# A change to a kernel

A Trainium2 kernel in raw Bass. Each change is traced through the code before it is run; then its result is given, and at the end why.

## The inputs

The reference program's inputs, by name, type and shape:

~~~text
L0_attn_x: float32 [1, 2048, 128]
L0_attn_kernel: float32 [3, 16, 128, 64]
L0_attn_WO: float32 [1, 1024, 128]
L0_ffn_W1: float32 [512, 128]
L0_ffn_b1: float32 [512]
L0_ffn_W2: float32 [128, 512]
L0_ffn_b2: float32 [128]
L1_attn_qkv_w: float32 [3072, 128]
L1_attn_out_w: float32 [128, 1024]
L1_attn_bias_p: float32 [16, 1, 1]
L1_attn_bias_a: float32 [16, 1, 1]
L1_attn_rope_freqs: float32 [32]
L1_ffn_Wr: float32 [128, 8]
L1_ffn_br: float32 [8]
L1_ffn_ln_g: float32 [128]
L1_ffn_ln_b: float32 [128]
L1_ffn_W1: float32 [8, 128, 512]
L1_ffn_b1: float32 [8, 512]
L1_ffn_W2: float32 [8, 512, 128]
L1_ffn_b2: float32 [8, 128]
~~~

## The kernel

This version passes the check below. Parts that the changes do not touch are left out, as marked.

~~~python
import concourse.bass as bass
from concourse import mybir
from contextlib import ExitStack
F32 = mybir.dt.float32
F16 = mybir.dt.float16
BF16 = mybir.dt.bfloat16
ALU = mybir.AluOpType
ACT = mybir.ActivationFunctionType
AX = mybir.AxisListType
P = 128
D = 128
S = 2048
H = 16
DH = 64
NT = S // P
QC = 512
NC = S // QC
NCH = H * NC
NS = NT // 2
FF = 512
FT = FF // P
NE = 8
LN_EPS = 1e-05
PEAK_MIN = 1e-15
MAXROW = P
RING = 6
LAG = 2
ROUND = 12582912.0
LINE = 2 * S
SEGS = P // H
SEG = LINE // SEGS
BW = S - P + S - QC + QC
AHEAD = 2
NJ = 8
ROW_STEP, OUT_STEPS = 5, (3, 7)
class Memory:
    def __init__(self, nc, ctx):
        self.nc, self.ctx = nc, ctx
    def sb(self, name, shape, dt=F32):
        return self.ctx.enter_context(self.nc.sbuf_tensor(name, shape, dt))
    def ps(self, name, shape, dt=F32):
        return self.ctx.enter_context(self.nc.psum_tensor(name, shape, dt))
    def sem(self, name):
        return self.ctx.enter_context(self.nc.semaphore(name))
def flat(ap):
    return ap.rearrange("p a b -> p (a b)")
def constants_stage(nc, k, x):
    with ExitStack() as ctx:
        m = Memory(nc, ctx)
        zeroed, made, loaded = m.sem("c_zeroed"), m.sem("c_made"), m.sem("c_loaded")
        block = ctx.enter_context(nc.Block())
        @block.sync
        def _(sp):
            sp.dma_start(k.x[:, :, :], x.rearrange("a (t p) m -> p (a t) m", p=P)).then_inc(loaded, 16)
            sp.wait_ge(loaded, 16)
        @block.gpsimd
        def _(pool):
            nc.gpsimd.memset(k.ident[:, :], 0.0).then_inc(zeroed, 1)
            nc.gpsimd.memset(k.ones[:, :], 1.0)
            pool.wait_ge(zeroed, 1)
            nc.gpsimd.affine_select(out=k.ident[:, :], in_=k.ident[:, :], compare_op=ALU.not_equal, fill=1.0,
                                    base=0, pattern=[[-1, P]], channel_multiplier=1).then_inc(made, 1)
            pool.wait_ge(made, 1)
            nc.gpsimd.tensor_copy(k.ident16[:, :], k.ident[:, :])
def layernorm_stage(nc, k, tag, src, dst, dstT, affine=None):
    with ExitStack() as ctx:
# ... lines 67 to 75 left out
        def _(ve):
            for t in range(NT):
                nc.vector.bn_stats(stats[:, t, :], src[:, t, :]).then_inc(stats_done, 1)
            for t in range(NT):
                ve.wait_ge(stats_done, t + 1)
                nc.vector.bn_aggr(mv[:, t, :], stats[:, t, :]).then_inc(mv_done, 1)
            ve.wait_ge(mv_done, NT)
            nc.vector.tensor_scalar(std[:, :], mv[:, :, 1], LN_EPS, None, ALU.add).then_inc(var_done, 1)
            ve.wait_ge(std_done, 1)
            nc.vector.reciprocal(rstd[:, :], std[:, :]).then_inc(rstd_done, 1)
            ve.wait_ge(rstd_done, 1)
            if affine is not None:
                ve.wait_ge(affine[2], 32)
            for t in range(NT):
                ins = nc.vector.tensor_scalar(dst[:, t, :], src[:, t, :], mv[:, t, 0:1], rstd[:, t:t + 1],
                                              ALU.subtract, ALU.mult)
                if affine is None:
                    ins.then_inc(tile_done, 1)
                else:
                    gain, shift, _ = affine
                    ins.then_inc(scaled, 1)
                    ve.wait_ge(scaled, 2 * t + 1)
                    nc.vector.tensor_tensor(dst[:, t, :], dst[:, t, :], gain, ALU.mult).then_inc(scaled, 1)
                    ve.wait_ge(scaled, 2 * t + 2)
                    nc.vector.tensor_tensor(dst[:, t, :], dst[:, t, :], shift, ALU.add).then_inc(tile_done, 1)
        @block.tensor
        def _(pe):
            for t in range(NT):
                pe.wait_ge(tile_done, t + 1)
                nc.tensor.transpose(tp[:, t // 4, t % 4, :], dst[:, t, :], k.ident[:, :]).then_inc(turned, 1)
        @block.scalar
        def _(act):
            act.wait_ge(var_done, 1)
            nc.scalar.activation(std[:, :], std[:, :], ACT.Sqrt).then_inc(std_done, 1)
            for g in range(4):
                act.wait_ge(turned, 4 * g + 4)
                nc.scalar.activation(dstT[:, 4 * g * P:4 * (g + 1) * P], flat(tp[:, g, :, :]), ACT.Copy)\
                   .then_inc(copied, 1)
def ternary_ffn_stage(nc, k, t_in, gate, w0, w0_loaded):
    with ExitStack() as ctx:
# ... lines 116 to 118 left out
        NW = 3 * H * DH // P
        NG = (NW + H) // 4
# ... lines 121 to 129 left out
        raw = room[:, FT * S:FT * S + NW * D].rearrange("p (t m) -> p t m", m=D)
        out2 = room[:, FT * S + NW * D:FT * S + NW * D + 2 * H * DH].rearrange("p (h a d) -> p h a d", h=H, a=2)
        pos = k.room[:, 2 * S:3 * S].bitcast(mybir.dt.int32)
        ang, turns = flat(k.acc[:, :, :]), flat(gate[:, :, :])
# ... lines 134 to 144 left out
        loaded, mags, summed, scaled = m.sem("tf_loaded"), m.sem("tf_mags"), m.sem("tf_summed"), m.sem("tf_scaled")
# ... lines 146 to 149 left out
        def _(sp):
            sp.dma_start(w[:, 0, :].rearrange("p (j m) -> p j m", m=D),
                         W1.rearrange("(j p) m -> p j m", p=P)).then_inc(loaded, 16)
            sp.dma_start(w[:, 1, :], W2).then_inc(loaded, 16)
            sp.dma_start(bias1[:, :], b1.rearrange("(j p) -> p j", p=P),
                         allow_slow_non_contiguous=True).then_inc(loaded, 16)
            sp.dma_start(bias2[:, :], b2.rearrange("(a d) -> a d", a=1)).then_inc(loaded, 16)
            for q in range(P // 32):
                sp.dma_start(freq[32 * q:32 * q + 32, :], t_in["L1_attn_rope_freqs"].rearrange("(d a) -> d a", a=1),
                             allow_slow_non_contiguous=True).then_inc(freq_loaded, 16)
            for dst, src in ((k.slope, t_in["L1_attn_bias_p"]), (k.rate, t_in["L1_attn_bias_a"])):
                sp.dma_start(dst[:, :], bass.AP(src.tensor, src.offset, [[1, H], [0, P // H], [1, 1]]),
                             allow_slow_non_contiguous=True).then_inc(slopes_loaded, 16)
            sp.dma_start(raw[:, :, :], Wqkv.rearrange("(t p) m -> p t m", p=P)).then_inc(raw_loaded, 16)
            for half in range(2):
                sp.dma_start(out2[:, :, half, :], Wo.rearrange("m (h d) -> m h d", h=H)).then_inc(out_loaded, 16)
        @block.gpsimd
        def _(pool):
            nc.gpsimd.iota(pos, pattern=[[1, S]], base=0, channel_multiplier=0).then_inc(positions, 1)
            nc.gpsimd.iota(placei[:, :], pattern=[[1, 1]], base=0, channel_multiplier=1).then_inc(positions, 1)
            nc.gpsimd.iota(linei[:, :], pattern=[[1, SEG]], base=-(S - 1), channel_multiplier=0).then_inc(positions, 1)
        @block.scalar
        def _(act):
            act.wait_ge(loaded, 64)
            for i in range(2):
                nc.scalar.activation(mag[:, i, :], w[:, i, :], ACT.Abs).then_inc(mags, 1)
            for i in range(2):
                act.wait_ge(turned, i + 1)
                nc.scalar.activation(wT[:, i, :], ps[:, 1 + i, :], ACT.Copy).then_inc(copied, 1)
            for j in range(FT):
                for c in range(NC):
                    n = NC * j + c
                    act.wait_ge(up, n + 1)
                    nc.scalar.activation(hT[:, j, c * QC:(c + 1) * QC], ps[:, n % 4, :], ACT.Gelu,
                                         bias=bias1[:, j:j + 1]).then_inc(act_done, 1)
            act.wait_ge(lined, 1)
            nc.scalar.activation(k.line[:, :], k.line[:, :], ACT.Abs).then_inc(logged, 1)
            act.wait_ge(logged, 1)
            nc.scalar.activation(k.line[:, :], k.line[:, :], ACT.Ln, scale=k.rate[:, 0:1], bias=k.ones[:, 0:1])\
               .then_inc(logged, 1)
            for g in range(NG):
                act.wait_ge(w_turned, g + 1)
                n = 4 * g
                if n < NW:
                    i, at = n // 8, (n % 8) * P
                    dst = k.w1[:, i, at:at + 4 * P]
                else:
                    dst = flat(k.wo1[:, n - NW:n - NW + 4, :])
                nc.scalar.activation(dst, ps[:, g % 4, :], ACT.Copy).then_inc(w_copied, 1)
            for i in range(2):
                act.wait_ge(reduced, i + 1)
                nc.scalar.activation(k.table[:, i, :], k.table[:, i, :], ACT.Sin).then_inc(sines, 1)
            for g in range(NT // 4):
                act.wait_ge(down, g + 1)
                nc.scalar.activation(flat(gate[:, 4 * g:4 * g + 4, :]), ps[:, 4 + g, :], ACT.Silu).then_inc(gated, 1)
        @block.vector
        def _(ve):
# ... lines 207 to 213 left out
            for i in range(2):
                link(nc.vector.reduce_sum(part[:, i:i + 1], mag[:, i, :], AX.X))
            ve.wait_ge(summed, 1)
            link(nc.vector.tensor_scalar(scale[:, :], ps[:, 0, 0:2], 1.0 / (FF * D), 1e-08, ALU.mult, ALU.max))
            link(nc.vector.tensor_scalar(above[:, :], scale[:, :], 0.5, None, ALU.mult))
            link(nc.vector.tensor_scalar(below[:, :], scale[:, :], -0.5, None, ALU.mult))
            for i in range(2):
# ... lines 221 to 223 left out
                link(nc.vector.tensor_tensor(t[:, i, :], t[:, i, :], w[:, i, :], ALU.subtract))
                nc.vector.tensor_tensor(t[:, i, :], t[:, i, :], w[:, i, :], ALU.add).then_inc(scaled, 1)
            ve.wait_ge(slopes_loaded, 32)
            link(nc.vector.tensor_scalar(k.rate[:, :], k.rate[:, :], 0.01, None, ALU.max))
# ... lines 228 to 235 left out
            link(nc.vector.tensor_copy(k.line[:, :], linei[:, :]))
            nc.vector.tensor_scalar(k.line[:, :], k.line[:, :], place[:, 0:1], None, ALU.add).then_inc(lined, 1)
            ve.wait_ge(w0_loaded, 80)
            peak_of_weights(nc, ve, link, w0, 3, hi[:, 0:3], lo[:, 0:3], k.amax[:, 0:3])
# ... lines 240 to 242 left out
            for i in range(2):
# ... lines 244 to 249 left out
                if i == 0:
                    link(nc.vector.tensor_scalar(r, r, HALF_PI, None, ALU.add))
                nc.vector.tensor_scalar(r, r, PI_INSIDE, -PI_INSIDE, ALU.min, ALU.max).then_inc(reduced, 1)
            ve.wait_ge(raw_loaded, 16)
            peak_of_weights(nc, ve, link, raw.rearrange("p (i t) m -> p i (t m)", i=3), 3, hi[:, 3:6], lo[:, 3:6],
                            k.amax[:, 3:6])
        @block.tensor
        def _(pe):
            pe.wait_ge(chain, 2)
            nc.tensor.matmul(ps[:, 0, 0:2], k.ones[:, 0:P], part[:, :], start=True, stop=True).then_inc(summed, 1)
            for i in range(2):
                pe.wait_ge(scaled, i + 1)
                for j in range(FT):
                    last = nc.tensor.transpose(ps[:, 1 + i, j * P:(j + 1) * P], t[:, i, j * P:(j + 1) * P],
                                               k.ident[:, :])
                last.then_inc(turned, 1)
            pe.wait_ge(copied, 2)
            for j in range(FT):
                for c in range(NC):
                    n = NC * j + c
                    if n >= 4:
                        pe.wait_ge(act_done, n - 3)
                    nc.tensor.matmul(ps[:, n % 4, :], wT[:, 0, j * P:(j + 1) * P], k.xnT[:, c * QC:(c + 1) * QC],
                                     start=True, stop=True).then_inc(up, 1)
            pe.wait_ge(act_done, FT * NC)
            pe.wait_ge(raw_loaded, 16)
            pe.wait_ge(out_loaded, 32)
            for g in range(NG):
                if g >= 4:
                    pe.wait_ge(w_copied, g - 3)
                for q in range(4):
                    n = 4 * g + q
                    src = raw[:, n, :] if n < NW else out2[:, n - NW, :, :].rearrange("p a d -> p (a d)")
                    last = nc.tensor.transpose(ps[:, g % 4, q * P:(q + 1) * P], src, k.ident[:, :])
                last.then_inc(w_turned, 1)
            for q in range(NT):
                o = ps[:, 4 + q // 4, (q % 4) * P:(q % 4 + 1) * P]
                for j in range(FT):
                    nc.tensor.matmul(o, hT[:, j, q * P:(q + 1) * P], wT[:, 1, j * P:(j + 1) * P],
                                     start=(j == 0), stop=False)
                last = nc.tensor.matmul(o, k.ones[0:1, 0:P], bias2[:, :], start=False, stop=True)
                if q % 4 == 3:
                    last.then_inc(down, 1)
def peak_of_weights(nc, ve, link, w, n, hi, lo, amax):
    for i in range(n):
# ... lines 295 to 300 left out
        def _(sp):
            for i in range(3):
                sp.dma_start(w[:, i, :].rearrange("p (h d) -> p h d", h=H),
                             W[i].rearrange("h m d -> m h d")).then_inc(loaded, 16)
            for half in range(2):
                sp.dma_start(k.wo[half * DH:(half + 1) * DH, :, :],
                             Wo[0].rearrange("(d h) m -> d h m", h=H)).then_inc(loaded, 16)
TWO_PI_PARTS = (6.28125, 2029.0 / 2**20, 2 * 3.141592653589793 - 6.28125 - 2029.0 / 2**20)
HALF_PI = 1.5707963267948966
PI_INSIDE = 3.1415925
def qkv_stage(nc, k, layer, w, rope=None):
    rotate = rope is not None
    with ExitStack() as ctx:
# ... lines 314 to 319 left out
        NB = 4
# ... lines 321 to 329 left out
        NV = NT
# ... lines 331 to 333 left out
        def _(sp):
            if layer == 0:
                sp.wait_ge(line_done, 1)
                sp.dma_start(k.bias_line.rearrange("h (s i) -> (h s) i", i=SEG), k.line[:, :]).then_inc(line_stored, 16)
            for n in range(2 * (H // 2)):
                pr, i = divmod(n, 2)
                sp.wait_ge(high, NV + 2 * n + 2)
                sp.wait_ge(low, NV + 2 * n + 2)
                sp.dma_start(k.qk_high[i, pr], oh[:, n % 2, :]).then_inc(stored[n % 2], 16)
                sp.dma_start(k.qk_low[i, pr], ol[:, n % 2, :]).then_inc(stored[n % 2], 16)
            for b in range(2):
                sp.wait_ge(stored[b], 32 * (H // 2))
            if layer == 0:
                sp.wait_ge(line_stored, 16)
        @block.vector
        def _(ve):
# ... lines 350 to 387 left out
            for j, (pr, i, half) in enumerate(pairs):
# ... lines 389 to 406 left out
                ve.wait_ge(high, n + 1)
                sl = slice(half * 1024, (half + 1) * 1024)
                nc.vector.tensor_tensor(ol[:, b, sl], ps[:, n % NB, :], oh[:, b, sl], ALU.subtract).then_inc(low, 1)
                if j in (4, 8, 12):
# ... lines 411 to 416 left out
        def _(act):
            for n in range(NV):
                act.wait_ge(job, n + 1)
                nc.scalar.activation(k.va[:, n, 0:512], ps[:, n % NB, 0:512], ACT.Copy).then_inc(high, 1)
            for j, (pr, i, half) in enumerate(pairs):
                n = NV + j
                b = (j // 2) % 2
                if j // 2 >= 2:
                    act.wait_ge(stored[b], 32 * (j // 4))
                if rotate:
                    act.wait_ge(rot, j + 1)
                    src = t1[:, j % 3, :]
                else:
                    act.wait_ge(job, n + 1)
                    src = ps[:, n % NB, :]
                nc.scalar.activation(oh[:, b, half * 1024:(half + 1) * 1024], src, ACT.Copy).then_inc(high, 1)
        @block.gpsimd
        def _(pool):
            if rotate:
                nc.gpsimd.tensor_copy(flat(k.wo[:, :, :]), flat(k.wo1[:, :, :]))
                for j in range(len(pairs)):
                    pool.wait_ge(prod, 2 * j + 2)
                    nc.gpsimd.tensor_tensor(t1[:, j % 3, :], t1[:, j % 3, :], t2[:, j % 3, :], ALU.add)\
                      .then_inc(rot, 1)
            else:
                pool.wait_ge(sloped, 1)
                nc.gpsimd.tensor_scalar(k.line[:, :], k.line[:, :], k.slope[:, 0:1], None, ALU.mult).then_inc(line_done, 1)
        @block.tensor
        def _(pe):
            if layer == 0:
                nc.tensor.transpose(ps[0:6, 0, 0:P], k.amax[:, :], k.ident[:, :]).then_inc(turned, 1)
                pe.wait_ge(scaled, 1)
                nc.tensor.matmul(ps[:, 1, 0:6], k.ones[0:6, 0:P], diag[:, :], start=True, stop=True).then_inc(peaked, 1)
                pe.wait_ge(wready, 1)
            for n in range(NV):
                if n >= NB:
                    pe.wait_ge(low, n - NB + 1)
                    pe.wait_ge(high, n - NB + 1)
                for c in range(2):
                    last = nc.tensor.matmul(ps[:, n % NB, c * 512:(c + 1) * 512], k.xnT[:, n * P:(n + 1) * P],
                                            w[:, 2, c * 512:(c + 1) * 512], start=True, stop=True)
                last.then_inc(job, 1)
            pe.wait_ge(wready, 2 if rotate else 3)
            for j, (pr, i, half) in enumerate(pairs):
                if rotate:
                    if j == 0:
                        pe.wait_ge(low, NV)
                        pe.wait_ge(high, NV)
                    if j >= 2:
                        pe.wait_ge(prod, 2 * (j - 1))
                    for c in range(2):
                        q0 = half * 1024 + c * 512
                        for u, mat in enumerate((w, wsw)):
                            last = nc.tensor.matmul(ps[:, 2 * (j % 2) + u, c * 512:(c + 1) * 512],
                                                    mat[:, i, pr * P:(pr + 1) * P], k.xnT[:, q0:q0 + 512],
                                                    start=True, stop=True)
                    last.then_inc(job, 1)
                    continue
                n = NV + j
                pe.wait_ge(low, n - NB + 1)
                pe.wait_ge(high, n - NB + 1)
                for c in range(2):
                    q0 = half * 1024 + c * 512
                    last = nc.tensor.matmul(ps[:, n % NB, c * 512:(c + 1) * 512], w[:, i, pr * P:(pr + 1) * P],
                                            k.xnT[:, q0:q0 + 512], start=True, stop=True)
                last.then_inc(job, 1)
def attention_stage(nc, k, layer, bias=False):
    with ExitStack() as ctx:
        m = Memory(nc, ctx)
        g = f"a{layer}_"
        qh, ql = m.sb(g + "qh", [P, 2 * S], F16), m.sb(g + "ql", [P, 2 * S], F16)
        kh, kl = m.sb(g + "kh", [P, 2 * S], F16), m.sb(g + "kl", [P, 2 * S], F16)
        lower = m.sb(g + "lower", [P, P], F16)
        rows = m.sb(g + "rows", [P, 2, QC], F16)
        m4w = m.sb(g + "m4w", [P, 4, P], F16)
        mx, m4 = m.sb(g + "mx", [P, 4, 2]), m.sb(g + "m4", [P, 4])
        rs = m.sb(g + "rs", [P, 2, 2])
        total = m.sb(g + "total", [P, 2, 2 * QC])
        osb = m.sb(g + "osb", [P, QC])
        prob = k.room[:, :].rearrange("p (r w) -> p r w", r=RING)
        st = m.ps(g + "st", [P, 2, 2 * QC])
        jb = m.ps(g + "jb", [P, 2 * QC])
        ov = m.ps(g + "ov", [P, QC])
        xb = m.ps(g + "xb", [P, QC])
        if bias:
            tab = m.sb(g + "tab", [P, 2, BW])
            junk = m.sb(g + "junk", [P, 2 * QC], BF16)
        ones_set, loaded = m.sem(g + "ones_set"), m.sem(g + "loaded")
        max_ready, max_done = m.sem(g + "max_ready"), m.sem(g + "max_done")
        merged, m4_done = m.sem(g + "merged"), m.sem(g + "m4_done")
        row_ready, row_done = m.sem(g + "row_ready"), m.sem(g + "row_done")
        st_ready, exp_done, added = m.sem(g + "st_ready"), m.sem(g + "exp_done"), m.sem(g + "added")
        zeroed, summed, folded = m.sem(g + "zeroed"), m.sem(g + "summed"), m.sem(g + "folded")
        pv_done, ov_saved = m.sem(g + "pv_done"), m.sem(g + "ov_saved")
        proj_ready, proj_done, rs_done = m.sem(g + "proj_ready"), m.sem(g + "proj_done"), m.sem(g + "rs_done")
        st_read = added if bias else exp_done
        loads = 8 + (1 if bias else 0)
        pool_adds = NS - 1
        block = ctx.enter_context(nc.Block())
        def summed_by(step):
            n, s = divmod(step, NS)
            return pool_adds * n + min(max(1, s), pool_adds)
        @block.sync
        def _(sp):
            for h in range(H):
                if h >= 1:
                    sp.wait_ge(loaded, 16 * loads * h)
                if h >= 2:
                    sp.wait_ge(st_read, NS * NC * (h - 1))
                at = slice((h % 2) * S, (h % 2 + 1) * S)
                pr, half = h // 2, slice((h % 2) * DH, (h % 2 + 1) * DH)
                for low in (slice(0, DH), slice(DH, P)):
                    sp.dma_start(qh[low, at], k.qk_high[0, pr][half, :]).then_inc(loaded, 16)
                    sp.dma_start(kh[low, at], k.qk_high[1, pr][half, :]).then_inc(loaded, 16)
                    sp.dma_start(ql[low, at], k.qk_low[0, pr][half, :]).then_inc(loaded, 16)
                    sp.dma_start(kl[low, at], k.qk_low[1, pr][half, :]).then_inc(loaded, 16)
                if bias:
                    sp.dma_start(tab[:, h % 2, :], k.bias_rows(h)).then_inc(loaded, 16)
        @block.tensor
        def _(pe):
            def maxima(n, j):
                if j == 0 and n % NC == 0:
                    pe.wait_ge(loaded, 16 * loads * (n // NC + 1))
                if NJ * n + j >= 1:
                    pe.wait_ge(max_done, NJ * n + j)
                base = (n // NC % 2) * S
                q0 = base + (n % NC) * QC + (j // 2) * P
                k0 = base + (j % 2) * 2 * QC
                nc.tensor.matmul(jb[:, 0:QC], qh[0:DH, q0:q0 + P], kh[0:DH, k0:k0 + QC], start=True, stop=True)
                nc.tensor.matmul(jb[:, QC:2 * QC], qh[DH:P, q0:q0 + P], kh[DH:P, k0 + QC:k0 + 2 * QC],
                                 start=True, stop=True).then_inc(max_ready, 1)
            def row(n):
                pe.wait_ge(m4_done, n + 1)
                if n >= 2:
                    pe.wait_ge(proj_done, 2 * (n - 2) + 1)
                for t in range(4):
                    last = nc.tensor.matmul(xb[:, t * P:(t + 1) * P], m4w[:, t, :], k.ident16[:, :],
                                            start=True, stop=True)
                last.then_inc(row_ready, 1)
            def scores(n, s):
                step = NS * n + s
                base = (n // NC % 2) * S
                q0 = base + (n % NC) * QC
                if s == 0:
                    pe.wait_ge(row_done, n + 1)
                if step >= 2:
                    pe.wait_ge(st_read, step - 1)
                for r, (keys, queries) in enumerate(((kh, qh), (kh, ql), (kl, qh), (lower, rows))):
                    for t in range(2):
                        half = slice(t * DH, (t + 1) * DH)
                        k0 = base + (2 * s + t) * P
                        w = lower[half, :] if r == 3 else keys[half, k0:k0 + P]
                        x = rows[half, n % 2, :] if r == 3 else queries[half, q0:q0 + QC]
                        last = nc.tensor.matmul(st[:, step % 2, t * QC:(t + 1) * QC], w, x,
                                                start=(r == 0), stop=(r == 3))
                last.then_inc(st_ready, 1)
            def values(n, s):
                step = NS * n + s
                pe.wait_ge(exp_done, step + 1)
                if s == 0 and n >= 1:
                    pe.wait_ge(ov_saved, n)
                h = n // NC
                for t in range(2):
                    last = nc.tensor.matmul(ov[t * DH:(t + 1) * DH, :], k.va[:, 2 * s + t, h * DH:(h + 1) * DH],
                                            prob[:, step % RING, t * QC:(t + 1) * QC],
                                            start=(s == 0), stop=(s == NS - 1))
                last.then_inc(pv_done, 1)
            def project(n, e):
                if e == 0:
                    pe.wait_ge(ov_saved, n + 1)
                    pe.wait_ge(folded, n + 1)
                    pe.wait_ge(row_done, n + 1)
                    if n >= 1:
                        pe.wait_ge(proj_done, 2 * n)
                else:
                    pe.wait_ge(row_done, min(n + 3, NCH))
                    pe.wait_ge(proj_done, 2 * n + 1)
                for t in range(2):
                    q = (2 * e + t) * P
                    nc.tensor.matmul(xb[:, 2 * P + t:2 * P + t + 1], total[:, n % 2, q:q + P], k.ones[:, 0:1],
                                     start=(t == 0), stop=True, skip_group_check=True)
                for t in range(2):
                    q = (2 * e + t) * P
                    last = nc.tensor.matmul(xb[:, t * P:(t + 1) * P], osb[:, q:q + P], k.wo[:, n // NC, :],
                                            start=False, stop=True, skip_group_check=True)
                last.then_inc(proj_ready, 1)
            pe.wait_ge(ones_set, 2)
            for j in range(NJ):
                maxima(0, j)
            row(0)
            for j in range(NJ):
                maxima(1, j)
            def ahead(n, s):
                if n + AHEAD < NCH:
                    maxima(n + AHEAD, s)
            def between(n, s):
                if s == ROW_STEP and n + 1 < NCH:
                    row(n + 1)
                if s in OUT_STEPS and n >= 1:
                    project(n - 1, OUT_STEPS.index(s))
            if bias:
                scores(0, 0)
            for n in range(NCH):
                for s in range(NS):
                    step = NS * n + s
                    if bias:
                        if step + 1 < NCH * NS:
                            scores(*divmod(step + 1, NS))
                        ahead(n, s)
                        between(n, s)
                    elif s % 2 == 0:
                        ahead(n, s)
                        scores(n, s)
                        scores(n, s + 1)
                        ahead(n, s + 1)
                        between(n, s + 1)
                    if s % 2 == 0 and step >= LAG:
                        values(*divmod(step - LAG, NS))
                        values(*divmod(step - LAG + 1, NS))
            for s in range(NS - LAG, NS):
                values(NCH - 1, s)
            for e in range(2):
                project(NCH - 1, e)
        @block.scalar
        def _(act):
            def divide_maxima(n):
                act.wait_ge(merged, n + 1)
                if n >= 1:
                    act.wait_ge(row_ready, n)
                nc.scalar.activation(m4w[:, :, 0:DH + 1:DH], m4[:, :].unsqueeze(2).broadcast_to([P, 4, 2]), ACT.Copy,
                                     scale=1.0 / MAXROW).then_inc(m4_done, 1)
            def row(n):
                act.wait_ge(row_ready, n + 1)
                nc.scalar.activation(rows[:, n % 2, :], xb[:, :], ACT.Copy).then_inc(row_done, 1)
            def exponent(n, s):
                step = NS * n + s
                r = step % RING
                if bias:
                    act.wait_ge(added, step + 1)
                    nc.scalar.activation(prob[:, r, :], prob[:, r, :], ACT.Exp, scale=k.sscale[:, layer:layer + 1])\
                       .then_inc(exp_done, 1)
                else:
                    act.wait_ge(st_ready, step + 1)
                    if step >= RING:
                        act.wait_ge(pv_done, step - RING + 1)
                        act.wait_ge(summed, summed_by(step - RING))
                    nc.scalar.activation(prob[:, r, :], st[:, step % 2, :], ACT.Exp, scale=k.sscale[:, layer:layer + 1])\
                       .then_inc(exp_done, 1)
            def copy_out(n):
                act.wait_ge(pv_done, NS * (n + 1))
                if n >= 1:
                    act.wait_ge(proj_ready, 2 * n)
                nc.scalar.activation(osb[:, :], ov[:, :], ACT.Copy).then_inc(ov_saved, 1)
            act.wait_ge(ones_set, 2)
            divide_maxima(0)
            row(0)
            for n in range(NCH):
                for s in range(NS):
                    exponent(n, s)
                    if s == (0 if bias else 1) and n >= 1:
                        copy_out(n - 1)
                    if s == 2 and n + 1 < NCH:
                        divide_maxima(n + 1)
                    if s == ROW_STEP and n + 1 < NCH:
                        row(n + 1)
            copy_out(NCH - 1)
        @block.vector
        def _(ve):
            def maxima(n, j):
                ve.wait_ge(max_ready, NJ * n + j + 1)
                if bias:
                    c0 = 2 * QC + (n % NC) * QC + (j // 2) * P - (j % 2) * 2 * QC
                    nc.vector.tensor_tensor_reduce(
                        out=junk[:, :], in0=jb[:, :], in1=tab[:, n // NC % 2, c0:c0 + 2 * QC][:, ::-1], scale=1.0,
                        scalar=-3.0e38, op0=ALU.add, op1=ALU.max, accum_out=mx[:, j // 2, j % 2:j % 2 + 1])\
                      .then_inc(max_done, 1)
                else:
                    nc.vector.reduce_max(mx[:, j // 2, j % 2:j % 2 + 1], jb[:, :], AX.X).then_inc(max_done, 1)
            def merge(n):
                ve.wait_ge(max_done, NJ * n + NJ)
                if n >= 1:
                    ve.wait_ge(m4_done, n)
                nc.vector.tensor_reduce(m4[:, :], mx[:, :, :], AX.X, ALU.max).then_inc(merged, 1)
                ve.wait_ge(merged, n + 1)
            def add_bias(n, s):
                step = NS * n + s
                ve.wait_ge(st_ready, step + 1)
                if step >= RING:
                    ve.wait_ge(pv_done, step - RING + 1)
                    ve.wait_ge(summed, summed_by(step - RING))
                c0 = S - QC + 2 * s * P - (n % NC) * QC
                first = tab[:, n // NC % 2, c0:c0 + QC]
                window = bass.AP(first.tensor, first.offset, [first.ap[0], [P, 2], [1, QC]])
                p = prob[:, step % RING, :].rearrange("p (t q) -> p t q", t=2)
                x = st[:, step % 2, :].rearrange("p (t q) -> p t q", t=2)
                nc.vector.tensor_tensor(p[:, :, ::-1], x[:, :, ::-1], window, ALU.add).then_inc(added, 1)
            def invert(n, e):
                ve.wait_ge(proj_ready, 2 * n + e + 1)
                nc.vector.reciprocal(rs[:, e, :], xb[:, 2 * P:2 * P + 2]).then_inc(rs_done, 1)
            def accumulate(n, e):
                ve.wait_ge(rs_done, 2 * n + e + 1)
                for t in range(2):
                    a = k.acc[:, (n % NC) * 4 + 2 * e + t, :]
                    last = nc.vector.scalar_tensor_tensor(a, xb[:, t * P:(t + 1) * P], rs[:, e, t:t + 1], a,
                                                          ALU.mult, ALU.add)
                last.then_inc(proj_done, 1)
            ve.wait_ge(ones_set, 2)
            for j in range(NJ):
                maxima(0, j)
            merge(0)
            for j in range(NJ):
                maxima(1, j)
            for n in range(NCH):
                if n + 1 < NCH:
                    merge(n + 1)
                for s in range(NS):
                    if bias:
                        add_bias(n, s)
                    if n + AHEAD < NCH:
                        maxima(n + AHEAD, s)
                    if s in OUT_STEPS and n >= 1:
                        invert(n - 1, OUT_STEPS.index(s))
                        accumulate(n - 1, OUT_STEPS.index(s))
            for e in range(2):
                invert(NCH - 1, e)
                accumulate(NCH - 1, e)
        @block.gpsimd
        def _(pool):
            pieces = (flat(m4w[:, :, :]), lower[:, :], flat(k.acc[:, :, :]))
            for piece in pieces:
                nc.gpsimd.memset(piece, 0.0).then_inc(zeroed, 1)
            pool.wait_ge(zeroed, len(pieces))
            nc.gpsimd.memset(lower[0:1, :], -float(MAXROW)).then_inc(ones_set, 1)
            nc.gpsimd.memset(lower[DH:DH + 1, :], -float(MAXROW)).then_inc(ones_set, 1)
            for n in range(NCH):
                t = total[:, n % 2, :]
                if n >= 2:
                    pool.wait_ge(proj_ready, 2 * (n - 1))
                for s in range(1, pool_adds + 1):
                    step = NS * n + s
                    pool.wait_ge(exp_done, step + 1)
                    first = prob[:, (step - 1) % RING, :] if s == 1 else t
                    if s >= 2:
                        pool.wait_ge(summed, pool_adds * n + s - 1)
                    nc.gpsimd.tensor_tensor(t, first, prob[:, step % RING, :], ALU.add).then_inc(summed, 1)
                pool.wait_ge(summed, pool_adds * (n + 1))
                nc.gpsimd.tensor_tensor(t[:, 0:QC], t[:, 0:QC], t[:, QC:2 * QC], ALU.add).then_inc(folded, 1)
def combine_stage(nc, k, layer, gate, out=None):
    with ExitStack() as ctx:
        m = Memory(nc, ctx)
        prod, summed, stored = m.sem(f"m{layer}_prod"), m.sem(f"m{layer}_sum"), m.sem(f"m{layer}_stored")
        block = ctx.enter_context(nc.Block())
        @block.vector
        def _(ve):
            for t in range(NT):
                nc.vector.tensor_tensor(k.acc[:, t, :], k.acc[:, t, :], gate[:, t, :], ALU.mult).then_inc(prod, 1)
            for t in range(NT):
                ve.wait_ge(prod, t + 1)
                nc.vector.tensor_tensor(k.x[:, t, :], k.x[:, t, :], k.acc[:, t, :], ALU.add).then_inc(summed, 1)
        if out is not None:
            @block.sync
            def _(sp):
                o = out.rearrange("a (t p) m -> p (a t) m", p=P)
                for q in range(4):
                    sp.wait_ge(summed, 4 * q + 4)
                    sp.dma_start(o[:, 4 * q:4 * q + 4, :], k.x[:, 4 * q:4 * q + 4, :]).then_inc(stored, 16)
                sp.wait_ge(stored, 64)
def experts_stage(nc, k, t):
    with ExitStack() as outer:
# ... lines 786 to 788 left out
        oneT, oneT16 = mo.sb("ex_oneT", [NE, S]), mo.sb("ex_oneT16", [NE, S], F16)
        prob = mo.sb("ex_prob", [P, NT])
        w1 = mo.sb("ex_w1", [D, NE, FF])
        w2 = flat(k.va[:, :, :])[:, 2 * (NE + FT) * QC:2 * (NE + FT) * QC + FT * NE * D]
# ... lines 793 to 795 left out
        def start_loads(sp):
# ... lines 797 to 799 left out
            for j in range(FT):
                sp.dma_start(w2[:, j, :, :], t["L1_ffn_W2"][:, j * P:(j + 1) * P, :].rearrange("e f d -> f e d"))\
                  .then_inc(weights_loaded, 16)
        router_stage(nc, k, t, onehot, oneT, oneT16, prob, start_loads)
        layernorm_stage(nc, k, "n2_", k.xn, k.acc, nT, affine=(gain[:, :], shift[:, :], affine_loaded))
        expert_products_stage(nc, k, t, nT, onehot, oneT, oneT16, prob, w1, w2, weights_loaded)
def router_stage(nc, k, t, onehot, oneT, oneT16, prob, start_loads):
    with ExitStack() as ctx:
        m = Memory(nc, ctx)
# ... lines 809 to 811 left out
        e, top = m.sb("rt_e", [P, NT, NE]), m.sb("rt_top", [P, NT])
# ... lines 813 to 819 left out
        def _(sp):
            sp.dma_start(wr[:, :], t["L1_ffn_Wr"]).then_inc(loaded, 16)
            sp.dma_start(br[:, :], t["L1_ffn_br"].rearrange("(a e) -> a e", a=1)).then_inc(loaded, 16)
            start_loads(sp)
        @block.gpsimd
        def _(pool):
            nc.gpsimd.iota(ranki[:, :, :], pattern=[[0, NT], [-1, NE]], base=NE, channel_multiplier=0)\
              .then_inc(counted, 1)
        @block.tensor
        def _(pe):
            pe.wait_ge(loaded, 32)
            for q in range(NT):
                nc.tensor.matmul(ps[:, q, :], k.xnT[:, q * P:(q + 1) * P], wr[:, :], start=(q == 0), stop=False,
                                 skip_group_check=True)
                last = nc.tensor.matmul(ps[:, q, :], k.ones[0:1, 0:P], br[:, :], start=False, stop=True,
                                        skip_group_check=True)
            last.then_inc(made, 1)
            pe.wait_ge(chosen, 1)
            for q in range(NT):
                last = nc.tensor.transpose(tp[:, q // 4, (q % 4) * P:(q % 4 + 1) * P], onehot[:, q, :], k.ident[:, :])
            last.then_inc(turned, 1)
        @block.vector
        def _(ve):
            done = 0
            def link(ins):
                nonlocal done
                done += 1
                ins.then_inc(chain, 1)
                ve.wait_ge(chain, done)
            def over(ap):
                return ap.unsqueeze(2).broadcast_to([P, NT, NE])
            ve.wait_ge(made, 1)
            link(nc.vector.tensor_copy(logit[:, :, :], ps[:, :, :]))
            link(nc.vector.tensor_reduce(top[:, :], logit[:, :, :], AX.X, ALU.max))
            nc.vector.tensor_tensor(e[:, :, :], logit[:, :, :], over(top[:, :]), ALU.subtract).then_inc(shifted, 1)
            ve.wait_ge(counted, 1)
            link(nc.vector.tensor_copy(rank[:, :, :], ranki[:, :, :]))
            link(nc.vector.tensor_tensor(logit[:, :, :], logit[:, :, :], over(top[:, :]), ALU.is_ge))
            link(nc.vector.tensor_tensor(logit[:, :, :], logit[:, :, :], rank[:, :, :], ALU.mult))
            link(nc.vector.tensor_reduce(top[:, :], logit[:, :, :], AX.X, ALU.max))
            nc.vector.tensor_tensor(onehot[:, :, :], logit[:, :, :], over(top[:, :]), ALU.is_equal).then_inc(chosen, 1)
            ve.wait_ge(exped, 1)
            link(nc.vector.tensor_reduce(prob[:, :], e[:, :, :], AX.X, ALU.add))
            link(nc.vector.reciprocal(prob[:, :], prob[:, :]))
        @block.scalar
        def _(act):
            act.wait_ge(shifted, 1)
            nc.scalar.activation(e[:, :, :], e[:, :, :], ACT.Exp).then_inc(exped, 1)
            act.wait_ge(turned, 1)
            for c in range(4):
                nc.scalar.activation(oneT[:, c * 512:(c + 1) * 512], tp[:, c, :], ACT.Copy).then_inc(copied, 1)
                nc.scalar.activation(oneT16[:, c * 512:(c + 1) * 512], tp[:, c, :], ACT.Copy).then_inc(copied, 1)
def expert_products_stage(nc, k, t, nT, onehot, oneT, oneT16, prob, w1, w2, weights_loaded):
    with ExitStack() as ctx:
        m = Memory(nc, ctx)
# ... lines 875 to 889 left out
        def _(sp):
            sp.dma_start(b1[:, :], t["L1_ffn_b1"]).then_inc(loaded, 16)
            sp.dma_start(b2[:, :], t["L1_ffn_b2"]).then_inc(loaded, 16)
        @block.tensor
        def _(pe):
            pe.wait_ge(picked, 1)
            def masks(c):
                for e in range(NE):
                    n = NE * c + e
                    if n >= 2:
                        pe.wait_ge(maskd, n - 1)
                    nc.tensor.matmul(mk[:, n % 2, :], pick[:, e, :], oneT16[:, c * QC:(c + 1) * QC],
                                     start=True, stop=True).then_inc(spread, 1)
            masks(0)
            pe.wait_ge(loaded, 32)
            pe.wait_ge(weights_loaded, 16 * (1 + FT))
            for c in range(NC):
                pe.wait_ge(maskd, NE * (c + 1))
                for j in range(FT):
                    n = FT * c + j
                    if n >= 2:
                        pe.wait_ge(relu_done, n - 1)
                    nc.tensor.matmul(up[:, n % 2, :], b1[:, j * P:(j + 1) * P], oneT[:, c * QC:(c + 1) * QC],
                                     start=True, stop=False)
                    for e in range(NE):
                        last = nc.tensor.matmul(up[:, n % 2, :], w1[:, e, j * P:(j + 1) * P], masked[:, c % 2, e, :],
                                                start=False, stop=(e == NE - 1))
                    last.then_inc(up_done, 1)
                if c + 1 < NC:
                    masks(c + 1)
                pe.wait_ge(relu_done, FT * (c + 1))
                for q in range(4):
                    n = 4 * c + q
                    if n >= 1:
                        pe.wait_ge(sum_done, n)
                    nc.tensor.matmul(bb[:, 0:D], oneT[:, n * P:(n + 1) * P], b2[:, :], start=True, stop=True)
                    for half in range(2):
                        for j in range(FT):
                            last = nc.tensor.matmul(
                                dn[:, half, :], hT[:, c % 2, j, q * P:(q + 1) * P],
                                w2[:, j, 4 * half:4 * half + 4, :].rearrange("p e d -> p (e d)"),
                                start=(j == 0), stop=(j == FT - 1))
                    last.then_inc(dn_done, 1)
        @block.vector
        def _(ve):
            nc.vector.tensor_copy(pick[:, :, :], k.ident[0:NE, 0:NE].unsqueeze(2).broadcast_to([NE, NE, P]))\
              .then_inc(picked, 1)
            def mask(c):
                for e in range(NE):
                    n = NE * c + e
                    ve.wait_ge(spread, n + 1)
                    nc.vector.tensor_tensor(masked[:, c % 2, e, :], mk[:, n % 2, :], nT[:, c * QC:(c + 1) * QC],
                                            ALU.mult).then_inc(maskd, 1)
            mask(0)
            done = 0
            for c in range(NC):
                if c + 1 < NC:
                    if c >= 1:
                        ve.wait_ge(up_done, FT * c)
                    mask(c + 1)
                for q in range(4):
                    n = 4 * c + q
                    ve.wait_ge(dn_done, n + 1)
                    nc.vector.tensor_copy(y[:, n, :], bb[:, 0:D]).then_inc(chain, 1)
                    done += 1
                    for e in range(NE):
                        ve.wait_ge(chain, done)
                        ins = nc.vector.scalar_tensor_tensor(
                            y[:, n, :], dn[:, e // 4, (e % 4) * D:(e % 4 + 1) * D], onehot[:, n, e:e + 1],
                            y[:, n, :], ALU.mult, ALU.add)
                        if e < NE - 1:
                            ins.then_inc(chain, 1)
                            done += 1
                        else:
                            ins.then_inc(sum_done, 1)
        @block.scalar
        def _(act):
            for c in range(NC):
                if c >= 2:
                    act.wait_ge(dn_done, 4 * (c - 1))
                for j in range(FT):
                    n = FT * c + j
                    act.wait_ge(up_done, n + 1)
                    nc.scalar.activation(hT[:, c % 2, j, :], up[:, n % 2, :], ACT.Relu).then_inc(relu_done, 1)
            for n in range(NT):
                act.wait_ge(sum_done, n + 1)
                nc.scalar.activation(k.gate[:, n, :], y[:, n, :], ACT.Silu, scale=prob[:, n:n + 1]).then_inc(gated, 1)
class Shared:
    pass
def build(nc, t, out):
    with ExitStack() as ctx:
        m = Memory(nc, ctx)
        k = Shared()
        k.x = m.sb("x", [P, NT, D])
        k.room = m.sb("room", [P, RING * 2 * QC])
        k.xn = k.room[:, 0:NT * D].rearrange("p (t d) -> p t d", d=D)
        k.xnT = k.room[:, NT * D:NT * D + S]
        k.acc = m.sb("acc", [P, NT, D])
        k.gate = m.sb("gate", [P, NT, D])
        k.va = m.sb("va", [P, NT, H * DH])
        k.wo = m.sb("wo", [P, H, D])
        k.sscale = m.sb("sscale", [P, 2])
        k.slope, k.rate, k.line = m.sb("slope", [P, 1]), m.sb("rate", [P, 1]), m.sb("line", [P, SEG])
        k.amax = m.sb("amax", [P, 6])
        k.ident, k.ident16 = m.sb("ident", [P, P]), m.sb("ident16", [P, P], F16)
        k.ones = m.sb("ones", [P, P])
        k.qk_high = nc.dram_tensor("qk_high", (2, H // 2, P, S), F16, kind="Internal").ap()
        k.qk_low = nc.dram_tensor("qk_low", (2, H // 2, P, S), F16, kind="Internal").ap()
        k.bias_line = nc.dram_tensor("bias_line", (H, LINE), F32, kind="Internal").ap()
        def bias_rows(h):
            rows = bass.AP(k.bias_line.tensor, 0, [[LINE, H], [1, P], [1, BW]])
            return rows[bass.ds(h, 1)].rearrange("a p w -> (a p) w")
        k.bias_rows = bias_rows
        with (nc.sbuf_tensor("w1", [P, 3, H * DH], F32) as w1, nc.sbuf_tensor("wo1", [P, H, D], F32) as wo1,
              nc.sbuf_tensor("rope", [P, 2, S], F32) as table):
            k.w1, k.wo1, k.table = w1, wo1, table
            with nc.sbuf_tensor("w0", [P, 3, H * DH], F32) as w, nc.semaphore("w0_loaded") as w_loaded:
                constants_stage(nc, k, t["L0_attn_x"])
                start_weight_loads(nc, k, w, t["L0_attn_kernel"], t["L0_attn_WO"], w_loaded)
                layernorm_stage(nc, k, "n0_", k.x, k.xn, k.xnT)
                ternary_ffn_stage(nc, k, t, k.gate, w, w_loaded)
                qkv_stage(nc, k, 0, w)
            attention_stage(nc, k, 0)
            combine_stage(nc, k, 0, k.gate)
            layernorm_stage(nc, k, "n1_", k.x, k.xn, k.xnT)
            experts_stage(nc, k, t)
            qkv_stage(nc, k, 1, w1, rope=table)
        attention_stage(nc, k, 1, bias=True)
        combine_stage(nc, k, 1, k.gate, out)
_INS = ['L0_attn_x', 'L0_attn_kernel', 'L0_attn_WO', 'L0_ffn_W1', 'L0_ffn_b1', 'L0_ffn_W2', 'L0_ffn_b2',
        'L1_attn_qkv_w', 'L1_attn_out_w', 'L1_attn_bias_p', 'L1_attn_bias_a', 'L1_attn_rope_freqs',
        'L1_ffn_Wr', 'L1_ffn_br', 'L1_ffn_ln_g', 'L1_ffn_ln_b', 'L1_ffn_W1', 'L1_ffn_b1', 'L1_ffn_W2', 'L1_ffn_b2']
def kernel(**inputs):
# ... lines 1023 to 1028 left out
    for name in _INS:
        a = _np.ascontiguousarray(inputs[name])
        arrays[f"in_{name}"] = a
        args[name] = nc.dram_tensor(f"in_{name}", a.shape, _mybir.dt.from_np(a.dtype), kind="ExternalInput").ap()
    out = nc.dram_tensor("out_0", (1, S, D), F32, kind="ExternalOutput").ap()
# ... lines 1034 to 1037 left out
~~~

## The check

Each version is built for the chip and then run in the instruction-level simulator with its race detector on. The run must end, and the outputs must be finite and agree with the reference within bounds. A version can fail by a data race, a semaphore race, a deadlock, NaN or inf, wrong values, a read of memory that it has not written, or a refusal by the build. The simulator fills memory that was never written with NaN and refuses most reads of bytes that still belong to an earlier tile.

## Change 1, to the kernel above

~~~diff
--- before.py
+++ after.py
@@ -33,6 +33,7 @@
 AHEAD = 2
 NJ = 8
 ROW_STEP, OUT_STEPS = 5, (3, 7)
+LOWERED = (4, 2)
 class Memory:
     def __init__(self, nc, ctx):
         self.nc, self.ctx = nc, ctx
@@ -491,7 +492,7 @@
         m4w = m.sb(g + "m4w", [P, 4, P], F16)
         mx, m4 = m.sb(g + "mx", [P, 4, 2]), m.sb(g + "m4", [P, 4])
         rs = m.sb(g + "rs", [P, 2, 2])
-        total = m.sb(g + "total", [P, 2, 2 * QC])
+        sums, total = m.sb(g + "sums", [P, 2, 2 * QC]), m.sb(g + "total", [P, QC])
         osb = m.sb(g + "osb", [P, QC])
         prob = k.room[:, :].rearrange("p (r w) -> p r w", r=RING)
         st = m.ps(g + "st", [P, 2, 2 * QC])
@@ -515,7 +516,7 @@
         block = ctx.enter_context(nc.Block())
         def summed_by(step):
             n, s = divmod(step, NS)
-            return pool_adds * n + min(max(1, s), pool_adds)
+            return pool_adds * n + (1, 1, 2, 2, 3, 4, 5, 6)[s]
         @block.sync
         def _(sp):
             for h in range(H):
@@ -561,7 +562,8 @@
                     pe.wait_ge(row_done, n + 1)
                 if step >= 2:
                     pe.wait_ge(st_read, step - 1)
-                for r, (keys, queries) in enumerate(((kh, qh), (kh, ql), (kl, qh), (lower, rows))):
+                rounds = ((kh, qh), (kh, ql), (kl, qh)) + (((lower, rows),) if bias else ())
+                for r, (keys, queries) in enumerate(rounds):
                     for t in range(2):
                         half = slice(t * DH, (t + 1) * DH)
                         k0 = base + (2 * s + t) * P
@@ -569,7 +571,15 @@
                         x = rows[half, n % 2, :] if r == 3 else queries[half, q0:q0 + QC]
                         last = nc.tensor.matmul(st[:, step % 2, t * QC:(t + 1) * QC], w, x,
                                                 start=(r == 0), stop=(r == 3))
-                last.then_inc(st_ready, 1)
+                if bias:
+                    last.then_inc(st_ready, 1)
+            def subtract_maxima(n, s):
+                for i in range(2):
+                    for t in range(2):
+                        quarter = slice((2 * t + i) * 32, (2 * t + i + 1) * 32)
+                        last = nc.tensor.matmul(st[:, (NS * n + s + i) % 2, t * QC:(t + 1) * QC], lower[quarter, :],
+                                                rows[quarter, n % 2, :], start=False, stop=True)
+                    last.then_inc(st_ready, 1)
             def values(n, s):
                 step = NS * n + s
                 pe.wait_ge(exp_done, step + 1)
@@ -593,14 +603,14 @@
                     pe.wait_ge(proj_done, 2 * n + 1)
                 for t in range(2):
                     q = (2 * e + t) * P
-                    nc.tensor.matmul(xb[:, 2 * P + t:2 * P + t + 1], total[:, n % 2, q:q + P], k.ones[:, 0:1],
+                    nc.tensor.matmul(xb[:, 2 * P + t:2 * P + t + 1], total[:, q:q + P], k.ones[:, 0:1],
                                      start=(t == 0), stop=True, skip_group_check=True)
                 for t in range(2):
                     q = (2 * e + t) * P
                     last = nc.tensor.matmul(xb[:, t * P:(t + 1) * P], osb[:, q:q + P], k.wo[:, n // NC, :],
                                             start=False, stop=True, skip_group_check=True)
                 last.then_inc(proj_ready, 1)
-            pe.wait_ge(ones_set, 2)
+            pe.wait_ge(ones_set, LOWERED[layer])
             for j in range(NJ):
                 maxima(0, j)
             row(0)
@@ -628,6 +638,7 @@
                         ahead(n, s)
                         scores(n, s)
                         scores(n, s + 1)
+                        subtract_maxima(n, s)
                         ahead(n, s + 1)
                         between(n, s + 1)
                     if s % 2 == 0 and step >= LAG:
@@ -643,7 +654,7 @@
                 act.wait_ge(merged, n + 1)
                 if n >= 1:
                     act.wait_ge(row_ready, n)
-                nc.scalar.activation(m4w[:, :, 0:DH + 1:DH], m4[:, :].unsqueeze(2).broadcast_to([P, 4, 2]), ACT.Copy,
+                nc.scalar.activation(m4w[:, :, ::32], m4[:, :].unsqueeze(2).broadcast_to([P, 4, 4]), ACT.Copy,
                                      scale=1.0 / MAXROW).then_inc(m4_done, 1)
             def row(n):
                 act.wait_ge(row_ready, n + 1)
@@ -667,7 +678,7 @@
                 if n >= 1:
                     act.wait_ge(proj_ready, 2 * n)
                 nc.scalar.activation(osb[:, :], ov[:, :], ACT.Copy).then_inc(ov_saved, 1)
-            act.wait_ge(ones_set, 2)
+            act.wait_ge(ones_set, LOWERED[layer])
             divide_maxima(0)
             row(0)
             for n in range(NCH):
@@ -720,7 +731,7 @@
                     last = nc.vector.scalar_tensor_tensor(a, xb[:, t * P:(t + 1) * P], rs[:, e, t:t + 1], a,
                                                           ALU.mult, ALU.add)
                 last.then_inc(proj_done, 1)
-            ve.wait_ge(ones_set, 2)
+            ve.wait_ge(ones_set, LOWERED[layer])
             for j in range(NJ):
                 maxima(0, j)
             merge(0)
@@ -746,21 +757,27 @@
             for piece in pieces:
                 nc.gpsimd.memset(piece, 0.0).then_inc(zeroed, 1)
             pool.wait_ge(zeroed, len(pieces))
-            nc.gpsimd.memset(lower[0:1, :], -float(MAXROW)).then_inc(ones_set, 1)
-            nc.gpsimd.memset(lower[DH:DH + 1, :], -float(MAXROW)).then_inc(ones_set, 1)
+            for u in range(LOWERED[layer]):
+                nc.gpsimd.memset(lower[u * P // LOWERED[layer]:u * P // LOWERED[layer] + 1, :], -float(MAXROW))\
+                  .then_inc(ones_set, 1)
             for n in range(NCH):
-                t = total[:, n % 2, :]
-                if n >= 2:
-                    pool.wait_ge(proj_ready, 2 * (n - 1))
-                for s in range(1, pool_adds + 1):
+                for i, s in enumerate((1, 3, 4, 5, 6, 7)):
                     step = NS * n + s
+                    a = sums[:, (n + i) % 2, :]
                     pool.wait_ge(exp_done, step + 1)
-                    first = prob[:, (step - 1) % RING, :] if s == 1 else t
-                    if s >= 2:
-                        pool.wait_ge(summed, pool_adds * n + s - 1)
-                    nc.gpsimd.tensor_tensor(t, first, prob[:, step % RING, :], ALU.add).then_inc(summed, 1)
+                    if i >= 2:
+                        pool.wait_ge(summed, pool_adds * n + i - 1)
+                    if i == 1 and n >= 1:
+                        pool.wait_ge(folded, n)
+                    first = a if i >= 2 else prob[:, (step - 1) % RING, :]
+                    nc.gpsimd.tensor_tensor(a, first, prob[:, step % RING, :], ALU.add).then_inc(summed, 1)
+                pool.wait_ge(summed, pool_adds * n + 6)
+                a = sums[:, n % 2, :]
+                nc.gpsimd.tensor_tensor(a, a, sums[:, (n + 1) % 2, :], ALU.add).then_inc(summed, 1)
                 pool.wait_ge(summed, pool_adds * (n + 1))
-                nc.gpsimd.tensor_tensor(t[:, 0:QC], t[:, 0:QC], t[:, QC:2 * QC], ALU.add).then_inc(folded, 1)
+                if n >= 1:
+                    pool.wait_ge(proj_ready, 2 * n)
+                nc.gpsimd.tensor_tensor(total[:, :], a[:, 0:QC], a[:, QC:2 * QC], ALU.add).then_inc(folded, 1)
 def combine_stage(nc, k, layer, gate, out=None):
     with ExitStack() as ctx:
         m = Memory(nc, ctx)
~~~

### Trace

1. The hunks, in diff order.
 - `LOWERED = (4, 2)` is a new constant, indexed by layer.
 - `total` [P,2,1024] becomes `sums` [P,2,1024] plus `total` [P,512].
 - `summed_by` gets a table of eight entries.
 - `scores` has three rounds in layer 0 and four in layer 1. In layer 0 it loses `then_inc(st_ready, 1)`.
 - `subtract_maxima` is new: it reads `lower` and `rows` by 32-partition quarters, writes the four `st` banks and increments `st_ready`.
 - `project` reads a one-slot `total`.
 - Three `ones_set` waits become `LOWERED[layer]`.
 - `subtract_maxima(n, s)` is called after each pair of `scores`.
 - `m4w` is written at columns `::32`.
 - Pool memsets `LOWERED[layer]` rows of `lower`. Its add chain splits into two slots with a merge, and the fold writes `total` after a `proj_ready` wait.

2. Space, layer 0 attention, bytes per partition. x, acc, gate and wo take 4*8192 = 32768, room 24576, va 65536, line 2048, ident, ident16 and ones 1280, small tensors under 150. That is about 126350. w1 + wo1 + rope = 12288 + 8192 + 16384 = 36864, giving 163214. Attention adds qh..kl 32768, lower 256, rows 2048, m4w 1024, mx/m4/rs about 96, sums 8192, total 2048, osb 2048 = 48480, so about 211700. Against about 208 KiB this leaves about 1.3 KiB. Layer 1 drops 36864 and adds tab 31744 and junk 2048, so it is smaller. It fits, closely.

3. Values of the subtracted maximum. `m4w[:, :, ::32]` has shape [P,4,4], matching `broadcast_to([P, 4, 4])`. PE's `row` transposes it, so `rows` holds m/128 in partitions 0, 32, 64, 96 and zero elsewhere (m4w was memset).
 Layer 0: u = 0..3 gives `u * P // 4` = 0, 32, 64, 96, so each quarter holds one row of -128 and contributes -m.
 Layer 1: u = 0, 1 gives 0 and 64. A half covers rows 0 and 32, but `lower[32]` is zero, so it contributes -m once. Both are right.

4. Does anything read `lower` or `m4w` early? Pool waits `zeroed` 3 and then issues 4 (or 2) memsets, each incrementing `ones_set`. PE, ACT and DVE wait for exactly that total. Closed.

5. Are the quarter operands legal? Both operands start on the same partition 0, 32, 64 or 96 with K=32 and f16. The Trainium skill's TensorE page lists those four starts for row tiles and recommends 32-partition slices for small K. M is 128 and N is 512, one bank.

6. Could two row tiles write one bank together? The page on PSUM warns that different row tiles may not. The four products go to: i=0,t=0 rows 0-31, bank (step%2, 0); i=0,t=1 rows 64-95, bank (step%2, 1); i=1,t=0 rows 32-63, bank (other, 0); i=1,t=1 rows 96-127, bank (other, 1). These are four different banks. The earlier writer of a t=0 bank used rows 0-63, of a t=1 bank rows 64-127; each quarter lies within its bank's earlier row tile, so they share array rows and are not concurrent tiles.

7. Accumulation groups: r=0 has `start=True`, r=1,2 leave the group open, and the quarter matmul has `start=False, stop=True` on the same 512 columns. No other matmul with `start=True` goes to those banks between: `subtract_maxima` directly follows `scores(n, s + 1)`, which uses the other slot.

8. `st_ready` counts: each pair increments twice, i=0 for step s, i=1 for s+1, so exponent's `step + 1` still matches. The increment sits on t=1; TensorE completes matmuls in program order, so t=0 is done as well. ACT may then read slot s%2 while i=1 writes the other slot's banks.

9. Does delaying `st_ready` for s until after `scores(n, s + 1)` deadlock? That call waits `exp_done` >= step-1, here meaning exponents up to s-1, whose `st_ready` came from the previous pair. At n=0,s=0 neither call waits on it. At s=6 it needs exponent 5, released at the pair s=4. No cycle.

10. `rows` reuse: row(n+2) overwrites slot n%2. PE issues it at (n+1,5), after `subtract_maxima(n, 6)`, and ACT waits its `row_ready`; in-order completion covers the reads.

11. Pool chain, n=0. i=0: sums0 = p0+p1, count 1. i=1: sums1 = p2+p3, count 2. i=2 (s=4) waits 1: sums0 += p4. i=3 waits 2: sums1 += p5. i=4 waits 3: sums0 += p6. i=5 waits 4: sums1 += p7. Then wait 6, merge (count 7 = `pool_adds`), wait 7, fold. All eight blocks are included once. Each wait i-1 covers add i-2, the last writer of that slot, since one FIFO engine feeds `summed`.

12. Does `summed_by` free a ring slot early? Blocks 0,1 are read by add 1; 2,3 by add 2; 4..7 by adds 3..6. The table (1,1,2,2,3,4,5,6) says exactly this. `exp_done` waits at s=1 and s=3 also cover the even partner.

13. Slot swap at n=1: i=0 writes sums1, last read by merge 0; Pool had waited `summed` 7 before fold 0. i=1 writes sums0, read by fold 0; it waits `folded` 1. A middle trip n=30: i=1 writes slot 1, read by fold 29; the wait is `folded` 30. Later adds follow these in the queue with their own count waits. Closed.

14. One-slot `total`: fold n waits `proj_ready` 2n, meaning both projections of n-1, its only readers, have completed. `project(n, 0)` waits `folded` n+1. Its columns reach (2+1)*128+128 = 512, the width of `total`.

15. Can that wait close a cycle? Fold n needs `project(n-1, 1)`, issued at (n,7). It needs row(n+1) from (n,5), and accumulate(n-1,0) from (n,3). `project(n-1, 0)` at (n,3) needs fold n-1, which needs `project(n-2, 1)` from (n-1,7). Exponent (or `add_bias`) at (n,6) needs add 7n+1, behind fold n-1 only. In layer 1, `scores(n+1, 0)` precedes the projection at (n,7) and waits `added` 8n+7, i.e. through (n,6); that too needs add 7n+1. At the end fold 63 waits `proj_ready` 126, from `project(62, 1)` in trip 63, before the tail. No cycle.

16. Weighing: no fault was found. The riskiest access is the 32-row accumulation into `st`, closed by four distinct banks and the group's unbroken `start=False`; the single `total` is closed by `pool.wait_ge(proj_ready, 2 * n)`. The remaining doubt is a build refusal over space or partition 96. The forecast is that the check passes.

Verdict before the run: it passes the check (chance of passing: 80 in 100).

### Result

The version passed the check. It also gave the right result on a Trainium2 chip.

## Why change 1 passed

A near version was refused by the build:

~~~text
AssertionError: ran out of SBUF while allocating tensor a0_osb (dt.float32[128, 512]); need 2048B, have 1152B (base=228192, top=229344)
  line 1049, in kernel: build(nc, args, out)
  line 1027, in build: attention_stage(nc, k, 0)
  line 496, in attention_stage: osb = m.sb(g + "osb", [P, QC])
  line 41, in sb: return self.ctx.enter_context(self.nc.sbuf_tensor(name, shape, dt))
~~~

From that version to this one:

~~~diff
--- before.py
+++ after.py
@@ -493,5 +493,5 @@
         mx, m4 = m.sb(g + "mx", [P, 4, 2]), m.sb(g + "m4", [P, 4])
         rs = m.sb(g + "rs", [P, 2, 2])
-        total, other = m.sb(g + "total", [P, 2, 2 * QC]), m.sb(g + "other", [P, 2 * QC])
+        sums, total = m.sb(g + "sums", [P, 2, 2 * QC]), m.sb(g + "total", [P, QC])
         osb = m.sb(g + "osb", [P, QC])
         prob = k.room[:, :].rearrange("p (r w) -> p r w", r=RING)
@@ -604,5 +604,5 @@
                 for t in range(2):
                     q = (2 * e + t) * P
-                    nc.tensor.matmul(xb[:, 2 * P + t:2 * P + t + 1], total[:, n % 2, q:q + P], k.ones[:, 0:1],
+                    nc.tensor.matmul(xb[:, 2 * P + t:2 * P + t + 1], total[:, q:q + P], k.ones[:, 0:1],
                                      start=(t == 0), stop=True, skip_group_check=True)
                 for t in range(2):
@@ -762,19 +762,21 @@
                   .then_inc(ones_set, 1)
             for n in range(NCH):
-                t = total[:, n % 2, :]
-                if n >= 2:
-                    pool.wait_ge(proj_ready, 2 * (n - 1))
                 for i, s in enumerate((1, 3, 4, 5, 6, 7)):
                     step = NS * n + s
-                    a = t if i % 2 == 0 else other[:, :]
+                    a = sums[:, (n + i) % 2, :]
                     pool.wait_ge(exp_done, step + 1)
                     if i >= 2:
                         pool.wait_ge(summed, pool_adds * n + i - 1)
+                    if i == 1 and n >= 1:
+                        pool.wait_ge(folded, n)
                     first = a if i >= 2 else prob[:, (step - 1) % RING, :]
                     nc.gpsimd.tensor_tensor(a, first, prob[:, step % RING, :], ALU.add).then_inc(summed, 1)
                 pool.wait_ge(summed, pool_adds * n + 6)
-                nc.gpsimd.tensor_tensor(t, t, other[:, :], ALU.add).then_inc(summed, 1)
+                a = sums[:, n % 2, :]
+                nc.gpsimd.tensor_tensor(a, a, sums[:, (n + 1) % 2, :], ALU.add).then_inc(summed, 1)
                 pool.wait_ge(summed, pool_adds * (n + 1))
-                nc.gpsimd.tensor_tensor(t[:, 0:QC], t[:, 0:QC], t[:, QC:2 * QC], ALU.add).then_inc(folded, 1)
+                if n >= 1:
+                    pool.wait_ge(proj_ready, 2 * n)
+                nc.gpsimd.tensor_tensor(total[:, :], a[:, 0:QC], a[:, QC:2 * QC], ALU.add).then_inc(folded, 1)
 def combine_stage(nc, k, layer, gate, out=None):
     with ExitStack() as ctx:
~~~

The tight place is SBUF in layer 0, where `w1`, `wo1` and `rope` are still allocated while `attention_stage(nc, k, 0)` takes its buffers. The line that keeps it right is `sums, total = m.sb(g + "sums", [P, 2, 2 * QC]), m.sb(g + "total", [P, QC])`: 8192 + 2048 = 10240 bytes per partition.

The near version had `total` as [P, 2, 2 * QC] plus `other` as [P, 2 * QC], 8192 + 4096 = 12288. Its message shows base 228192 and top 229344: 1152 left, 2048 needed for `a0_osb`, so 896 short. The 2048 saved puts the base at 226144; `osb` then ends at 228192 with 1152 to spare. The rule comes from the message: the next tensor must fit between base and top.

The smaller layout needs new order, which the code supplies. Both `sums` slots are used in each trip and swap roles, so `pool.wait_ge(folded, n)` keeps add i = 1 off the slot that fold n-1 still reads. The single `total` is rewritten only after `pool.wait_ge(proj_ready, 2 * n)`, when both projections of n-1 have read it. Without the `proj_ready` wait the fold's write would be unordered against PE's reads of `total`; without the `folded` wait only Pool's own queue order would stand between fold n-1 and that add (neither was run).

The trace in hindsight. The forecast was right. Step 2 decided it: the layer 0 sum of about 211700 against about 208 KiB names the place where the near version was refused. Its "about 1.3 KiB" was an estimate; the message gives 1152 bytes. Steps 13 to 15 close the waits that pay for the smaller buffers; recounted, slot 1 at n = 30, `folded` 30 and `proj_ready` 126 for fold 63 hold. Step 16 ranked the `st` accumulation as riskiest, with space only as remaining doubt. The pass settles the doubts over space and over operands starting at partition 96; the chip run gave right values with the 32-row accumulation. No step rested on left-out lines.

To carry over. When a change adds a working buffer to a nearly full SBUF stage, add the live tensors in bytes for the layer that holds most. If buffers are shrunk or shared to fit, check that each rewritten slot waits for its last reader.
